# A change to a kernel

A Trainium2 kernel in Tile for eight cores. Each change is traced through the code before it is run; then its result is given, and at the end why.

## The inputs

From the reference program:

~~~python
kernel_name = 'mk_conv_seq_d2_conv_nchw64_9b43a4'
~~~

The reference program's inputs, by name, type and shape, before any split over the cores:

~~~text
x: bfloat16 [8, 64, 64, 64]
L0_conv_g_w: bfloat16 [32, 64]
L0_conv_g_b: bfloat16 [32]
L0_conv_theta_w: bfloat16 [32, 64]
L0_conv_theta_b: bfloat16 [32]
L0_conv_phi_w: bfloat16 [32, 64]
L0_conv_phi_b: bfloat16 [32]
L0_conv_W_w: bfloat16 [64, 32]
L0_conv_W_b: bfloat16 [64]
L0_conv_Wz1_w: bfloat16 [64, 32]
L0_conv_Wz1_b: bfloat16 [64]
L0_conv_mb: bfloat16 [32, 256]
L1_conv_weight: bfloat16 [64, 64]
~~~

## The kernel

This version passes the check below. Lines that stand in the diff are not repeated here, as marked.

~~~python
import concourse.bass as bass
import concourse.tile as tile
from concourse import mybir
from concourse.masks import make_identity
BF = mybir.dt.bfloat16
# ... lines 6 to 18 stand in the diff
def kernel(tc, ins, outs):
    nc = tc.nc
# ... lines 21 to 289 stand in the diff
        nc.tensor.matmul(pf[0:1, 0:1], gsum[:], onecol[:], start=True, stop=True)
        nc.vector.tensor_copy(fr[0:1, 0:1], pf[0:1, 0:1])
# ... lines 292 to 360 stand in the diff
~~~

## The check

Each version is built for the chip and then run in the instruction-level simulator with its race detector on. The run must end, and the outputs must be finite and agree with the reference within bounds. A version can fail by a data race, a semaphore race, a deadlock, NaN or inf, wrong values, a read of memory that it has not written, or a refusal by the build. The simulator fills memory that was never written with NaN and refuses most reads of bytes that still belong to an earlier tile. Tile gives a tile its slot at its first write; tiles of one tag take their slots in the order in which the code first writes them, while other ready work may be reordered; a deadlock over slots is found when the kernel is built.

## Change 1, to the kernel above

~~~diff
--- before.py
+++ after.py
@@ -6,13 +6,16 @@
 F32 = mybir.dt.float32
 AF = mybir.ActivationFunctionType
 OP = mybir.AluOpType
+AX = mybir.AxisListType
 C = 64
 N = 4096
 CI = 32
 NT = 8
 NJ = 32
-G = 3
+K2 = 85.0
+DL = -92.0
 LO, HI = 1e-20, 1e25
+BLO, BHI = 15.0, 175.0
 FORCE = 0
 def input_shard_spec():
     return {"x": (("core_a", "core_b", "hbm"), None, None, None)}
@@ -21,269 +24,443 @@
     out = outs[0]
     groups = [list(range(8))]
     scale = float(CI) ** -0.5
+    bufs = {"e3": 6, "e2": 14, "es": 10, "et": 2}
     with (
         tc.sbuf_pool(name="const", bufs=1) as cp,
         tc.sbuf_pool(name="work", bufs=2) as wp,
-        tc.sbuf_pool(name="epool", bufs=4) as ep,
-        tc.psum_pool(name="ps", bufs=2) as ps,
+        tc.sbuf_pool(name="epool", bufs=2) as ep,
+        tc.psum_pool(name="ps3", bufs=1) as ps3,
+        tc.psum_pool(name="ps2", bufs=1) as ps2,
         tc.psum_pool(name="pacc", bufs=1) as pacc,
-        tc.psum_pool(name="pm", bufs=1) as pm,
+        tc.psum_pool(name="pm", bufs=2) as pm,
     ):
         xin = ins["x"].rearrange("b c h w -> (b c) (h w)")
         col = lambda n: ins[n].rearrange("(c o) -> c o", o=1)
-        ttb = cp.tile([32, 65], BF, name="ttb")
-        ppb = cp.tile([32, 65], BF, name="ppb")
-        xq = cp.tile([128, N], BF, name="xq")
-        nc.scalar.dma_start(out=ttb[:, 0:64], in_=ins["L0_conv_theta_w"][:, :])
-        nc.sync.dma_start(out=ppb[:, 0:64], in_=ins["L0_conv_phi_w"][:, :])
-        nc.scalar.dma_start(out=ttb[:, 64:65], in_=col("L0_conv_theta_b"))
-        nc.sync.dma_start(out=xq[0:64, 0:512], in_=xin[:, 0:512])
-        nc.scalar.dma_start(out=xq[0:64, 512:1024], in_=xin[:, 512:1024])
-        nc.sync.dma_start(out=xq[0:64, 1024:2560], in_=xin[:, 1024:2560])
+        tw = cp.tile([32, 65], BF, name="tw")
+        pw = cp.tile([32, 65], BF, name="pw")
+        xs = cp.tile([65, N], BF, name="xs")
+        YX = cp.tile([128, N], BF, name="YX")
+        mbs = cp.tile([128, 256], BF, name="mbs")
         mbc = cp.tile([32, 256], BF, name="mbc")
-        nc.scalar.dma_start(out=ppb[:, 64:65], in_=col("L0_conv_phi_b"))
-        nc.scalar.dma_start(out=mbc[:], in_=ins["L0_conv_mb"][:, :])
-        nc.sync.dma_start(out=xq[0:64, 2560:4096], in_=xin[:, 2560:4096])
-        wg = cp.tile([96, 64], BF, name="wg")
-        gw = cp.tile([64, 32], BF, name="gw")
+        wg = cp.tile([32, 64], BF, name="wg")
+        w2 = cp.tile([128, 64], BF, name="w2")
+        wwst = cp.tile([64, 64], BF, name="wwst")
+        bst = cp.tile([128, 4], BF, name="bst")
+        ident = cp.tile([128, 128], BF, name="ident")
+        onecol = cp.tile([128, 1], BF, name="onecol")
+        warm = cp.tile([128, 1], F32, name="warm")
+        nc.sync.dma_start(out=tw[:, 0:64], in_=ins["L0_conv_theta_w"][:, :])
+        nc.scalar.dma_start(out=pw[:, 0:64], in_=ins["L0_conv_phi_w"][:, :])
+        nc.sync.dma_start(out=xs[0:64, 0:512], in_=xin[:, 0:512])
+        nc.scalar.dma_start(out=tw[:, 64:65], in_=col("L0_conv_theta_b"))
+        nc.scalar.dma_start(out=pw[:, 64:65], in_=col("L0_conv_phi_b"))
+        nc.sync.dma_start(out=xs[0:64, 512:1536], in_=xin[:, 512:1536])
+        nc.sync.dma_start(out=wg[:], in_=ins["L0_conv_g_w"][:, :])
+        nc.sync.dma_start(out=xs[0:64, 1536:2560], in_=xin[:, 1536:2560])
+        nc.sync.dma_start(out=xs[0:64, 2560:N], in_=xin[:, 2560:N])
+        nc.sync.dma_start(out=mbs[96:128, :], in_=ins["L0_conv_mb"][:, :])
+        nc.sync.dma_start(out=mbc[:], in_=ins["L0_conv_mb"][:, :])
+        nc.vector.memset(warm[:], 0.0)
+        nc.vector.memset(xs[64:65, 0:512], 1.0)
+        nc.scalar.activation(warm[:], warm[:], AF.Exp)
+        make_identity(nc, ident[:])
+        nc.gpsimd.memset(xs[64:65, 512:1536], 1.0)
+        nc.gpsimd.memset(xs[64:65, 1536:N], 1.0)
+        vg = cp.tile([128, NJ, 33], BF, name="vg")
         vmb = cp.tile([128, 2, 33], BF, name="vmb")
-        wwst = cp.tile([64, 64], BF, name="wwst")
-        w1 = cp.tile([64, 64], BF, name="w1")
-        bst = cp.tile([128, 8], BF, name="bst")
-        nc.gpsimd.dma_start(out=wg[0:32, :], in_=ins["L0_conv_g_w"][:, :])
-        nc.gpsimd.dma_start(out=wwst[:, 0:32], in_=ins["L0_conv_W_w"][:, :])
-        nc.gpsimd.dma_start(out=wwst[:, 32:64], in_=ins["L0_conv_Wz1_w"][:, :])
-        nc.sync.dma_start(out=w1[:], in_=ins["L1_conv_weight"][:, :])
-        for r in range(2):
-            nc.sync.dma_start(out=bst[r * 64:(r + 1) * 64, 2:3], in_=col("L0_conv_W_b"))
-            nc.sync.dma_start(out=bst[r * 64:(r + 1) * 64, 3:4], in_=col("L0_conv_Wz1_b"))
-        nc.sync.dma_start(out=bst[0:32, 4:5], in_=col("L0_conv_g_b"))
-        warm = cp.tile([128, 1], F32, name="warm")
-        nc.vector.memset(warm[:], 0.0)
-        nc.scalar.activation(warm[:], warm[:], AF.Exp)
-        nc.vector.memset(xq[64:128, 0:512], 1.0)
-        nc.vector.memset(xq[64:128, 512:N], 1.0)
-        lu = cp.tile([64, 128], BF, name="lu")
-        kb = cp.tile([128, 256], BF, name="kb")
-        U = cp.tile([128, N], BF, name="U")
-        lb = cp.tile([32, 128], BF, name="lb")
-        pw = pm.tile([128, 512], F32, name="pmt2", tag="pm")
-        nc.tensor.matmul(pw[0:64, 0:65], ppb[:, 0:64], ttb[:], start=True, stop=True)
-        nc.vector.tensor_copy(lu[:, 0:64], pw[0:64, 0:64])
-        nc.vector.tensor_scalar(lu[:, 64:128], pw[0:64, 64:65].to_broadcast([64, 64]), 1.0 / 64, None, OP.mult)
-        def u_step(t, p, eng):
-            nc.tensor.matmul(p, lu[:], xq[0:64, t * 512:(t + 1) * 512], start=True, stop=True)
-        def u_evac(t, p, eng):
-            sl = slice(t * 512, (t + 1) * 512)
-            if eng == "v":
-                nc.vector.tensor_copy(U[:, sl], p)
-            else:
-                nc.scalar.copy(U[:, sl], p)
-        onecol = cp.tile([128, 1], BF, name="onecol")
-        nc.gpsimd.memset(onecol[:], 1.0)
-        ident = cp.tile([128, 128], BF, name="ident")
-        make_identity(nc, ident[:])
-        for k in range(0, 8, 3):
-            pt = ps.tile([128, G * 512], F32, name="st", tag="s")
-            for b, t in enumerate(range(k, min(8, k + 3))):
-                u_step(t, pt[:, b * 512:(b + 1) * 512], None)
-            for b, t in enumerate(range(k, min(8, k + 3))):
-                u_evac(t, pt[:, b * 512:(b + 1) * 512], "v" if t % 3 != 1 else "s")
-        nc.vector.tensor_copy(lb[:, 0:64], ppb[:, 0:64])
-        nc.vector.tensor_scalar(lb[:, 64:128], ppb[:, 64:65].to_broadcast([32, 64]), 1.0 / 64, None, OP.mult)
-        pk = pm.tile([128, 512], F32, name="pmt2", tag="pm")
-        nc.tensor.matmul(pk[:, 0:256], lb[:], mbc[:], start=True, stop=True)
-        nc.vector.tensor_scalar(kb[:], pk[:, 0:256], scale, None, OP.mult)
-        vg = cp.tile([128, NJ, 33], BF, name="vg")
         nc.gpsimd.memset(vg[:, :, 32:33], 1.0)
         nc.gpsimd.memset(vmb[:, :, 32:33], 1.0)
-        mbT = pm.tile([128, 512], BF, name="pmt", tag="pm")
-        nc.tensor.transpose(mbT[:, 0:32], mbc[:, 0:128], ident[0:32, 0:32])
-        nc.tensor.transpose(mbT[:, 32:64], mbc[:, 128:256], ident[0:32, 0:32])
-        nc.tensor.transpose(mbT[0:64, 64:128], wwst[:], ident[0:64, 0:64])
-        nc.tensor.transpose(mbT[0:64, 128:160], wg[0:32, :], ident[0:32, 0:32])
-        ww = cp.tile([64, 128], BF, name="ww")
-        nc.vector.tensor_copy(gw[:], mbT[0:64, 128:160])
-        nc.vector.tensor_copy(vmb[:, :, 0:32], mbT[:, 0:64].rearrange("p (k c) -> p k c", c=32))
-        nc.vector.tensor_copy(ww[:, 0:64], mbT[0:64, 64:128])
-        nc.vector.tensor_copy(ww[:, 64:128], mbT[0:64, 64:128])
+        nc.gpsimd.memset(onecol[:], 1.0)
+        nc.sync.dma_start(out=wwst[:, 0:32], in_=ins["L0_conv_W_w"][:, :])
+        nc.sync.dma_start(out=wwst[:, 32:64], in_=ins["L0_conv_Wz1_w"][:, :])
+        nc.sync.dma_start(out=YX[64:128, :], in_=xin[:, :])
+        for r in range(2):
+            pr = slice(r * 64, (r + 1) * 64)
+            nc.sync.dma_start(out=w2[pr, :], in_=ins["L1_conv_weight"][:, :])
+            nc.sync.dma_start(out=bst[pr, 0:1], in_=col("L0_conv_W_b"))
+            nc.sync.dma_start(out=bst[pr, 1:2], in_=col("L0_conv_Wz1_b"))
+        nc.sync.dma_start(out=bst[0:32, 2:3], in_=col("L0_conv_g_b"))
+        def bank(dt=F32, name="pmt2"):
+            return pm.tile([128, 512 if dt == F32 else 1024], dt, name=name, tag="pm")
+        TH = cp.tile([128, N], BF, name="TH")
+        PH = cp.tile([128, N], BF, name="PH")
+        lt = cp.tile([65, 128], BF, name="lt")
+        lp = cp.tile([65, 128], BF, name="lp")
+        eye4 = ident[0:32, 0:32].rearrange("p (r c) -> p r c", r=1).to_broadcast([32, 4, 32])
+        p = bank()
+        nc.tensor.matmul(p[0:65, 0:128].rearrange("p (r c) -> p r c", r=4), tw[:], eye4, start=True, stop=True)
+        nc.vector.tensor_copy(lt[:], p[0:65, 0:128])
+        p = bank()
+        nc.tensor.matmul(p[0:65, 0:128].rearrange("p (r c) -> p r c", r=4), pw[:], eye4, start=True, stop=True)
+        nc.vector.tensor_copy(lp[:], p[0:65, 0:128])
+        nc.vector.memset(lp[64:65, 0:96], 0.0)
+        def proj(dst, w, t, eng):
+            sl = slice(t * 512, (t + 1) * 512)
+            p = bank()
+            nc.tensor.matmul(p[:], w[:], xs[:, sl], start=True, stop=True)
+            if eng == "s":
+                nc.scalar.copy(dst[:, sl], p[:])
+            else:
+                nc.vector.tensor_copy(dst[:, sl], p[:])
+        gw = cp.tile([64, 32], BF, name="gw")
+        def values(t):
+            p = bank()
+            for j in range(4):
+                jj = t * 4 + j
+                nc.tensor.matmul(p[:, j * 32:(j + 1) * 32], xs[0:64, jj * 128:(jj + 1) * 128], gw[:], start=True, stop=True)
+            nc.vector.tensor_copy(vg[:, t * 4:(t + 1) * 4, 0:32], p[:, 0:128].rearrange("p (j c) -> p j c", c=32))
+        proj(TH, lt, 0, "s")
+        proj(PH, lp, 0, "v")
+        wz = cp.tile([128, 128], BF, name="wz")
+        bf = cp.tile([128, 4], F32, name="bf")
+        zbias = bf[:, 1:2]
+        def setup_g():
+            p = bank(BF, "pmt")
+            nc.tensor.transpose(p[0:64, 0:32], wg[:], ident[0:32, 0:32])
+            nc.vector.tensor_copy(gw[:], p[0:64, 0:32])
+        def setup_m():
+            p = bank(BF, "pmt")
+            nc.tensor.transpose(p[:, 0:32], mbc[:, 0:128], ident[0:32, 0:32])
+            nc.tensor.transpose(p[:, 32:64], mbc[:, 128:256], ident[0:32, 0:32])
+            nc.tensor.transpose(p[0:64, 64:128], wwst[:], ident[0:64, 0:64])
+            nc.vector.tensor_scalar(mbs[96:128, :], mbs[96:128, :], scale, None, OP.mult)
+            nc.vector.tensor_copy(vmb[:, :, 0:32], p[:, 0:64].rearrange("p (k c) -> p k c", c=32))
+            for h in range(2):
+                nc.vector.tensor_copy(wz[0:64, h * 64:(h + 1) * 64], p[0:64, 64:128])
+        def setup_b():
+            p = bank()
+            nc.tensor.matmul(p[:, 0:1], wz[0:32, :], bst[0:32, 2:3], start=True, stop=True)
+            nc.vector.tensor_add(bf[:, 0:1], bst[:, 0:1], bst[:, 1:2])
+            nc.vector.tensor_add(bf[:, 1:2], bf[:, 0:1], p[:, 0:1])
         for h in range(2):
-            pg = pm.tile([128, 512], F32, name="pmt2", tag="pm")
-            for j in range(16):
-                jj = h * 16 + j
-                nc.tensor.matmul(pg[:, j * 32:(j + 1) * 32], xq[0:64, jj * 128:(jj + 1) * 128], gw[:], start=True, stop=True)
-            nc.vector.tensor_copy(vg[:, h * 16:(h + 1) * 16, 0:32], pg[:].rearrange("p (j c) -> p j c", c=32))
-        pb = pm.tile([128, 512], F32, name="pmt2", tag="pm")
-        bf = cp.tile([128, 8], F32, name="bf")
-        nc.tensor.matmul(pb[:, 0:1], ww[0:32, :], bst[0:32, 4:5], start=True, stop=True)
-        nc.vector.tensor_add(bf[:, 2:3], bst[:, 2:3], bst[:, 3:4])
-        nc.vector.tensor_add(bf[:, 3:4], bf[:, 2:3], pb[:, 0:1])
-        zbias = bf[:, 3:4]
-        ident2 = cp.tile([64, 128], BF, name="ident2")
-        nc.gpsimd.tensor_copy(ident2[:, 0:64], ident[0:64, 0:64])
-        nc.gpsimd.tensor_copy(ident2[:, 64:128], ident[0:64, 0:64])
-        negone = cp.tile([64, 64], BF, name="negone")
-        nc.gpsimd.memset(negone[:], -1.0 / 64)
+            nc.gpsimd.tensor_copy(wz[64:128, h * 64:(h + 1) * 64], ident[64:128, 64:128])
+        neg = cp.tile([128, 128], BF, name="neg")
+        nc.gpsimd.memset(neg[:], -1.0 / 128)
         zd = cp.tile([128, N], BF, name="zd")
         zk = cp.tile([128, N], BF, name="zk")
         zq = cp.tile([128, N], BF, name="zq")
-        nc.gpsimd.memset(zk[64:128, :], 1.0)
+        nc.gpsimd.memset(zk[64:96, :], 1.0)
+        nc.gpsimd.memset(zq[96:128, :], 1.0)
+        sel = cp.tile([128, 1], BF, name="sel")
+        nc.gpsimd.memset(sel[:], 0.0)
+        nc.gpsimd.memset(sel[64:96, :], 1.0)
+        half = cp.tile([128, 64], BF, name="half")
+        nc.gpsimd.tensor_scalar(half[:], w2[:], 0.5, None, OP.mult)
+        wcol = cp.tile([128, NJ], F32, name="wcol")
+        cacc = cp.tile([128, NT, 260], F32, name="cacc")
         vc = cp.tile([128, NJ, 65], BF, name="vc")
         nc.gpsimd.memset(vc[:, :, 64:65], 1.0)
         every = cp.tile([128, NT, 8, 260], BF, name="every")
         mine = cp.tile([128, NT, 260], BF, name="mine")
         nc.gpsimd.memset(mine[:, NT - 1, 256:260], 0.0)
-        lall = cp.tile([128, NT, 12], F32, name="lall")
-        state = {}
-        def scoresA(t, tiles):
-            st = ps.tile([128, G * 512], F32, name="st", tag="s")
-            qs = slice(t * 512, (t + 1) * 512)
-            for b, (kind, j) in enumerate(tiles):
+        wbias = cp.tile([128, 1], F32, name="wbias")
+        nc.gpsimd.memset(wbias[:], 0.5 * (DL - K2))
+        lab = cp.tile([128, NT, 8], F32, name="lab")
+        lcc = cp.tile([128, NT, 4], F32, name="lcc")
+        ball = cp.tile([128, NT, 4], F32, name="ball")
+        okf = cp.tile([128, 4], F32, name="okf")
+        cur = [0]
+        live = {k: 0 for k in bufs}
+        citems = []
+        chains = []
+        mustrun = {}
+        class Buf:
+            def __init__(self, tag, shape, refs):
+                while live[tag] >= bufs[tag]:
+                    assert citems or mustrun, tag
+                    if citems:
+                        citems.pop(0)[2]()
+                    else:
+                        k = min(mustrun)
+                        for _, f in mustrun.pop(k):
+                            f()
+                live[tag] += 1
+                self.tag, self.refs = tag, refs
+                self.t = ep.tile(shape, BF, name=tag, tag=tag, bufs=bufs[tag])
+            def done(self, k=1):
+                self.refs -= k
+                if self.refs == 0:
+                    live[self.tag] -= 1
+        def score_tile(width):
+            if width == 3:
+                return ps3.tile([128, 1536], F32, name="st3", tag="s3")
+            return ps2.tile([128, 1024], F32, name="st2", tag="s2")
+        acc_of = {}
+        def emit_A(n, tiles, width):
+            e = Buf("e%d" % width, [128, width * 512], len(tiles))
+            st = score_tile(width)
+            for b, (t, j) in enumerate(tiles):
                 o = st[:, b * 512:(b + 1) * 512]
-                lhs = kb if kind == "b" else U
-                nc.tensor.matmul(o, lhs[:, j * 128:(j + 1) * 128], xq[:, qs], start=True, stop=True)
-            return st
-        def scoresC(t, tiles):
-            st = ps.tile([128, G * 512], F32, name="st", tag="s")
-            for b, (kind, j) in enumerate(tiles):
-                nc.tensor.matmul(st[:, b * 512:(b + 1) * 512], zk[:, j * 128:(j + 1) * 128], zq[:, t * 512:(t + 1) * 512],
-                                 start=True, stop=True)
-            return st
-        def expo(st, n):
-            e = ep.tile([128, G * 512], BF, name="e", tag="e")
-            nc.scalar.activation(e[:, 0:n * 512], st[:, 0:n * 512], AF.Exp)
-            return e
-        def pv(key, e, tiles, last):
-            ph, t = key
-            if key not in state:
-                state[key] = pacc.tile([128, 512], F32, name="acc", tag="acc")
-                first = True
-            else:
-                first = False
-            acc = state[key]
-            for b, (kind, j) in enumerate(tiles):
-                for it in range(4):
-                    lhs = e[:, b * 512 + it * 128: b * 512 + (it + 1) * 128]
-                    if ph == "A":
-                        off = it * 66 + (33 if kind == "b" else 0)
-                        rhs, w = (vmb[:, j, :] if kind == "b" else vg[:, j, :]), 33
-                    else:
-                        off, rhs, w = it * 65, vc[:, j, :], 65
-                    nc.tensor.matmul(acc[:, off:off + w], lhs, rhs, start=first, stop=last and b == len(tiles) - 1,
-                                     skip_group_check=True)
-                    first = False
+                qs = slice(t * 512, (t + 1) * 512)
+                if j >= NJ:
+                    nc.tensor.matmul(o, mbs[96:128, (j - NJ) * 128:(j - NJ + 1) * 128], PH[96:128, qs], start=True, stop=True,
+                                     tile_position=(96, 0))
+                else:
+                    r = slice(b * 32, b * 32 + 32)
+                    nc.tensor.matmul(o, PH[r, j * 128:(j + 1) * 128], TH[r, qs], start=True, stop=True, tile_position=(b * 32, 0))
+            w = len(tiles) * 512
+            nc.scalar.activation(e.t[:, 0:w], st[:, 0:w], AF.Exp)
+            def run():
+                for b, (t, j) in enumerate(tiles):
+                    first = t not in acc_of
+                    if first:
+                        acc_of[t] = pacc.tile([128, 512], F32, name="acc", tag="acc")
+                    for it in range(4):
+                        off = it * 66 + (33 if j >= NJ else 0)
+                        nc.tensor.matmul(acc_of[t][:, off:off + 33], e.t[:, b * 512 + it * 128: b * 512 + (it + 1) * 128],
+                                         vmb[:, j - NJ, :] if j >= NJ else vg[:, j, :],
+                                         start=first, stop=j == NJ + 1, skip_group_check=True)
+                        first = False
+                    e.done()
+                    if j == NJ + 1:
+                        f = epiA(t)
+                        f[0]()
+                        chains.append([cur[0] + 2, [(264, f[1], 2), (300, f[2], 2), (300, f[3], 2), (250, f[4], 1)]])
+            mustrun.setdefault(n + LAG, []).append((100 * len(tiles), run))
+            return 240 + 160 * len(tiles)
         def epiA(t):
-            acc = state[("A", t)]
-            av = acc[:, 0:264].rearrange("p (i k c) -> p (i k) c", i=4, c=33)
+            av = acc_of[t][:, 0:264].rearrange("p (i k c) -> p (i k) c", i=4, c=33)
             yy = wp.tile([128, 4, 64], BF, name="yy")
-            YY = wp.tile([64, 512], BF, name="YY")
-            zsq = wp.tile([64, 512], BF, name="zsq")
+            zsq = wp.tile([128, 512], BF, name="zsq")
             qs = slice(t * 512, (t + 1) * 512)
             def s0():
                 rl = wp.tile([128, 8, 1], F32, name="rl")
-                nc.vector.tensor_copy(lall[:, t, 0:8], av[:, :, 32])
+                nc.vector.tensor_copy(lab[:, t, :], av[:, :, 32])
                 nc.vector.reciprocal(rl[:], av[:, :, 32:33])
                 nc.vector.tensor_tensor(yy[:].rearrange("p i (k c) -> p (i k) c", c=32), av[:, :, 0:32],
                                         rl[:].to_broadcast([128, 8, 32]), OP.mult)
             def s1():
-                p = pm.tile([128, 512], BF, name="pmt", tag="pm")
+                p = bank(BF, "pmt")
                 for it in range(4):
                     nc.tensor.transpose(p[0:64, it * 128:(it + 1) * 128], yy[:, it, :], ident[:])
-                nc.vector.tensor_copy(YY[:], p[0:64, :])
+                nc.vector.tensor_copy(YX[0:64, qs], p[0:64, 0:512])
             def s2():
-                p = pm.tile([128, 512], F32, name="pmt2", tag="pm")
-                nc.tensor.matmul(p[:], ww[:], YY[:], start=True, stop=False)
-                nc.tensor.matmul(p[:], ident2[:], xq[0:64, qs], start=False, stop=True)
+                p = bank()
+                nc.tensor.matmul(p[:], wz[:], YX[:, qs], start=True, stop=True)
                 nc.vector.tensor_scalar(zd[:, qs], p[:], zbias, None, OP.add)
                 nc.gpsimd.tensor_copy(zk[0:64, qs], zd[0:64, qs])
                 nc.gpsimd.tensor_copy(zq[0:64, qs], zd[0:64, qs])
-                nc.vector.tensor_mul(zsq[:], zd[0:64, qs], zd[0:64, qs])
+                nc.vector.tensor_mul(zsq[:], zd[:, qs], zd[:, qs])
             def s3():
-                p = pm.tile([128, 512], F32, name="pmt2", tag="pm")
-                nc.tensor.matmul(p[64:128, :], negone[:], zsq[:], start=True, stop=True)
-                nc.vector.tensor_copy(zq[64:128, qs], p[64:128, :])
+                p = bank()
+                nc.tensor.matmul(p[:], neg[:], zsq[:], start=True, stop=True)
+                nc.vector.tensor_copy(zq[64:96, qs], p[64:96, :])
+                nc.vector.tensor_copy(zk[96:128, qs], p[96:128, :])
             def s4():
-                p = pm.tile([128, 512], F32, name="pmt2", tag="pm")
+                p = bank()
                 for it in range(4):
                     j = t * 4 + it
-                    nc.tensor.matmul(p[:, it * 64:(it + 1) * 64], zd[0:64, j * 128:(j + 1) * 128], w1[:], start=True, stop=True)
+                    nc.tensor.matmul(p[:, it * 64:(it + 1) * 64], zd[:, j * 128:(j + 1) * 128], half[:], start=True, stop=True)
+                    nc.tensor.matmul(p[:, 256 + it:257 + it], zq[:, j * 128:(j + 1) * 128], sel[:], start=True, stop=True)
                 nc.vector.tensor_copy(vc[:, t * 4:(t + 1) * 4, 0:64], p[:, 0:256].rearrange("p (j c) -> p j c", c=64))
+                nc.vector.tensor_copy(ball[:, t, :], p[:, 256:260])
+                nc.scalar.activation(wcol[:, t * 4:(t + 1) * 4], ball[:, t, :], AF.Exp, bias=wbias[:], scale=-0.5)
+                new_units(t)
             return [s0, s1, s2, s3, s4]
-        def send(t, n):
-            with tc.collective(replica_groups=groups, shared_outs=[every[:, t]], sems=1) as cc:
-                (recv,) = cc.sems
-                inc = cc.remote_dma_broadcast_einops(every[:, t, :, 0:n], mine[:, t, 0:n], remote_sem=recv,
-                                                     repeat="R p f -> S p R f")
-                cc.wait_inc(recv, inc, acquire=[every[:, t]])
+        cqueue = []
+        got = {t: 0 for t in range(NT)}
+        pend = []
+        class Unit:
+            def __init__(self, t, u, sym):
+                self.t, self.u, self.sym = t, u, sym
+                self.e = [None] * 4
+                self.d = [None] * 4
+        def new_units(t):
+            if t < NT - 1:
+                us = [Unit(t, t, False)] + [Unit(t, u, True) for u in range(t)]
+            else:
+                us = [Unit(u, t, False) for u in range(t)] + [Unit(t, u, False) for u in range(t + 1)]
+            for v in us:
+                for k in range(4):
+                    cqueue.append([cur[0] + 2, v, k])
+        def emit_C(n, tiles, width):
+            sym = tiles[0][0].sym
+            kk = 128 if sym else 96
+            e = Buf("e%d" % width, [128, width * 512], sum(5 if sym else 1 for _ in tiles))
+            st = score_tile(width)
+            for b, (v, k) in enumerate(tiles):
+                j = v.u * 4 + k
+                nc.tensor.matmul(st[:, b * 512:(b + 1) * 512], zk[0:kk, j * 128:(j + 1) * 128],
+                                 zq[0:kk, v.t * 512:(v.t + 1) * 512], start=True, stop=True)
+            w = len(tiles) * 512
+            nc.scalar.activation(e.t[:, 0:w], st[:, 0:w], AF.Exp, bias=K2 if sym else DL)
+            ready = []
+            for b, (v, k) in enumerate(tiles):
+                v.e[k] = (e, b)
+                if not sym:
+                    v.d[k] = (e, b)
+                if k == 3:
+                    ready.append(v)
+            def scale_e():
+                for b, (v, k) in enumerate(tiles):
+                    if v.d[k] is None:
+                        d = Buf("es", [128, 512], 1)
+                        w = wcol[:, v.u * 4 + k:v.u * 4 + k + 1]
+                        if v.d[k] is None:
+                            nc.vector.tensor_scalar(d.t[:], e.t[:, b * 512:(b + 1) * 512], w, w, OP.mult, OP.mult)
+                            v.d[k] = (d, 0)
+                            e.done()
+            if sym:
+                for v, k in tiles:
+                    v.fix = getattr(v, "fix", []) + [scale_e]
+                mustrun.setdefault(n + LAG, []).append((0, scale_e))
+            for v in ready:
+                items(v, n + LAG)
+            return 263 * len(tiles) + 109
+        def add(t, p):
+            got[t] += 1
+            if got[t] == 1:
+                nc.vector.tensor_copy(cacc[:, t, :], p[:, 0:260])
+            elif got[t] < NT:
+                nc.vector.tensor_tensor(cacc[:, t, :], p[:, 0:260], cacc[:, t, :], OP.add)
+            else:
+                f = epiC(t, p)
+                f[0]()
+                chains.append([cur[0] + 1, [(140, f[1], 1), (0, f[2], 1)]])
+        def items(v, ready):
+            def direct():
+                if v.sym:
+                    for f in v.fix:
+                        f()
+                p = bank()
+                for k in range(4):
+                    d, b = v.d[k]
+                    for it in range(4):
+                        nc.tensor.matmul(p[:, it * 65:(it + 1) * 65], d.t[:, b * 512 + it * 128: b * 512 + (it + 1) * 128],
+                                         vc[:, v.u * 4 + k, :], start=k == 0 and it == 0, stop=k == 3, skip_group_check=True)
+                    d.done()
+                add(v.t, p)
+            et = []
+            def trans(h):
+                if h == 0:
+                    et.append(Buf("et", [128, 4, 512], 1))
+                pt = bank(BF, "pmt")
+                for i in range(2):
+                    it = h * 2 + i
+                    for k in range(4):
+                        e, b = v.e[k]
+                        nc.tensor.transpose(pt[:, i * 512 + k * 128: i * 512 + (k + 1) * 128],
+                                            e.t[:, b * 512 + it * 128: b * 512 + (it + 1) * 128], ident[:])
+                        e.done()
+                for i in range(2):
+                    w = wcol[:, v.t * 4 + h * 2 + i: v.t * 4 + h * 2 + i + 1]
+                    nc.vector.tensor_scalar(et[0].t[:, h * 2 + i, :], pt[:, i * 512:(i + 1) * 512], w, w, OP.mult, OP.mult)
+            def mirrored():
+                p = bank()
+                for it in range(4):
+                    for k in range(4):
+                        nc.tensor.matmul(p[:, k * 65:(k + 1) * 65], et[0].t[:, it, k * 128:(k + 1) * 128],
+                                         vc[:, v.t * 4 + it, :], start=it == 0 and k == 0, stop=it == 3, skip_group_check=True)
+                et[0].done()
+                add(v.u, p)
+            if v.sym:
+                citems.append([ready, 540, lambda: trans(0)])
+                if pend:
+                    citems.append([ready, 540, pend.pop()])
+                citems.append([ready, 540, lambda: trans(1)])
+                citems.append([ready, 540, direct])
+                pend.append(mirrored)
+            else:
+                citems.append([ready, 540, direct])
+                if pend:
+                    citems.append([ready, 540, pend.pop()])
+        def send(cc, t, n):
+            recv = cc.sems[t]
+            inc = cc.remote_dma_broadcast_einops(every[:, t, :, 0:n], mine[:, t, 0:n], remote_sem=recv, repeat="R p f -> S p R f")
+            cc.wait_inc(recv, inc, acquire=[every[:, t]])
             ov = out.rearrange("r c h w -> c r (h w)")
             for a in range(2):
-                (nc.sync if a == 0 else nc.gpsimd).dma_start(
-                    out=ov[:, :, t * 512 + a * 256: t * 512 + (a + 1) * 256], in_=every[a * 64:(a + 1) * 64, t, :, 0:256])
-        def epiC(t):
-            acc = state[("C", t)]
-            av = acc[:, 0:260].rearrange("p (i c) -> p i c", c=65)
+                nc.sync.dma_start(out=ov[:, :, t * 512 + a * 256: t * 512 + (a + 1) * 256],
+                                  in_=every[a * 64:(a + 1) * 64, t, :, 0:256])
+        def in_range(dst, src, n, lo, hi):
+            ok = wp.tile([128, 64], F32, name="ok")
+            nc.vector.tensor_scalar(ok[:, 0:n], src, lo, None, OP.is_ge)
+            nc.vector.scalar_tensor_tensor(ok[:, 0:n], src, hi, ok[:, 0:n], OP.is_le, OP.mult)
+            nc.vector.tensor_reduce(dst, ok[:, 0:n], AX.X, OP.min)
+        sent = [0]
+        def epiC(t, acc):
             yo = wp.tile([128, 2, 2, 64], BF, name="yo")
             def s0():
+                sm = wp.tile([128, 260], F32, name="csum")
+                nc.vector.tensor_tensor(sm[:], acc[:, 0:260], cacc[:, t, :], OP.add)
+                av = sm[:].rearrange("p (i c) -> p i c", c=65)
                 rl = wp.tile([128, 4, 1], F32, name="rlc")
-                nc.vector.tensor_copy(lall[:, t, 8:12], av[:, :, 64])
-                if t == NT - 1:
-                    ok = wp.tile([128, NT * 12], F32, name="ok")
-                    lf = lall[:].rearrange("p t k -> p (t k)")
-                    nc.vector.tensor_scalar(ok[:], lf, LO, None, OP.is_ge)
-                    nc.vector.scalar_tensor_tensor(ok[:], lf, HI, ok[:], OP.is_le, OP.mult)
-                    with nc.allow_low_precision("0 or 1"):
-                        nc.vector.tensor_reduce(mine[:, t, 256:257], ok[:], mybir.AxisListType.X, OP.min)
                 nc.vector.reciprocal(rl[:], av[:, :, 64:65])
                 for a in range(2):
                     nc.vector.tensor_tensor(yo[:, :, a, :], av[:, 2 * a:2 * a + 2, 0:64],
                                             rl[:, 2 * a:2 * a + 2].to_broadcast([128, 2, 64]), OP.mult)
+                nc.vector.tensor_copy(lcc[:, t, :], av[:, :, 64])
+                if t == NT - 1:
+                    in_range(okf[:, 2:3], lcc[:].rearrange("p t k -> p (t k)"), NT * 4, 1e-38, 1e36)
+                    with nc.allow_low_precision("0 or 1"):
+                        nc.vector.tensor_reduce(mine[:, t, 256:257], okf[:, 0:3], AX.X, OP.min)
             def s1():
-                p = pm.tile([128, 512], BF, name="pmt", tag="pm")
+                p = bank(BF, "pmt")
                 for h in range(2):
                     nc.tensor.transpose(p[:, h * 128:(h + 1) * 128], yo[:, h].rearrange("p a c -> p (a c)"), ident[:])
                 for a in range(2):
                     pr = slice(a * 64, (a + 1) * 64)
-                    nc.vector.tensor_tensor(mine[pr, t, 0:256], p[pr, 0:256], zd[pr, t * 512 + a * 256: t * 512 + (a + 1) * 256], OP.add)
+                    nc.vector.tensor_tensor(mine[pr, t, 0:256], p[pr, 0:256],
+                                            zd[pr, t * 512 + a * 256: t * 512 + (a + 1) * 256], OP.add)
             def s2():
-                send(t, 260 if t == NT - 1 else 256)
+                send(cc, t, 260 if t == NT - 1 else 256)
             return [s0, s1, s2]
-        def phase(ph, t):
-            tl = ([("b", 0), ("b", 1)] + [("a", j) for j in range(NJ)]) if ph == "A" else [("c", j) for j in range(NJ)]
-            ng = -(-len(tl) // G)
-            sizes = [len(tl) // ng + (1 if g < len(tl) % ng else 0) for g in range(ng)]
-            res, o = [], 0
-            for g, s in enumerate(sizes):
-                res.append((ph, t, tl[o:o + s], g == ng - 1))
-                o += s
-            return res
-        order = []
-        for t in range(NT):
-            order.append(("A", t))
-            if t == NT - 1:
-                for u in range(NT):
-                    order.append(("C", u))
-        seq = [g for p in order for g in phase(*p)]
-        agenda = {}
         LAG = 2
-        es = {}
-        for n in range(len(seq) + LAG + 8):
-            if n < len(seq):
-                ph, t, tiles, last = seq[n]
-                st = (scoresA if ph == "A" else scoresC)(t, tiles)
-                es[n] = expo(st, len(tiles))
-            m = n - LAG
-            if 0 <= m < len(seq):
-                ph, t, tiles, last = seq[m]
-                pv((ph, t), es.pop(m), tiles, last)
-                if last:
-                    for k, f in enumerate((epiA if ph == "A" else epiC)(t)):
-                        agenda.setdefault(n + k, []).append(f)
-            for f in agenda.pop(n, []):
-                f()
-        for k in sorted(agenda):
-            for f in agenda[k]:
-                f()
-        pf = pm.tile([128, 512], F32, name="pmt2", tag="pm")
+        aq = [(t, j) for t in range(NT) for j in range(NJ + 2)]
+        for n, f in [(0, setup_g), (0, lambda: proj(PH, lp, 1, "v")), (1, lambda: values(0)), (1, lambda: proj(PH, lp, 2, "v")),
+                     (2, lambda: values(1)), (2, lambda: proj(PH, lp, 3, "v")), (3, lambda: values(2)),
+                     (4, lambda: proj(PH, lp, 4, "v")), (4, lambda: values(3)), (5, lambda: proj(PH, lp, 5, "v")), (5, lambda: values(4)),
+                     (6, lambda: proj(PH, lp, 6, "v")), (7, lambda: values(5)), (8, lambda: proj(PH, lp, 7, "v")),
+                     (8, lambda: values(6)), (9, lambda: values(7)), (10, setup_m), (11, setup_b)] + [
+                     (9 + 2 * t, lambda t=t: proj(TH, lt, t, "v")) for t in range(1, NT)]:
+            mustrun.setdefault(n, []).append((430, f))
+        credit = 0.0
+        n = 0
+        with (
+            tc.collective(replica_groups=groups, shared_outs=[every[:]], sems=8) as cc,
+            tc.manual_schedule(engines={mybir.EngineType.PE, mybir.EngineType.Activation, mybir.EngineType.DVE}),
+        ):
+            checked = False
+            while aq or cqueue or citems or chains or mustrun or pend:
+                cur[0] = n
+                width = 3 if n % 2 == 0 else 2
+                ntile = 0
+                can_c = bool(cqueue) and cqueue[0][0] <= n
+                if aq and (width == 3 or not can_c):
+                    tiles, aq = aq[:width], aq[width:]
+                    credit -= emit_A(n, tiles, width)
+                    ntile = len(tiles)
+                elif can_c:
+                    tiles = []
+                    while cqueue and len(tiles) < width and cqueue[0][0] <= n and (not tiles or cqueue[0][1].sym == tiles[0][0].sym):
+                        q = cqueue.pop(0)
+                        tiles.append((q[1], q[2]))
+                    credit -= emit_C(n, tiles, width)
+                    ntile = len(tiles)
+                credit = min(credit + (ntile * 427 + 51 if ntile else 500), 1200)
+                for cost, f in mustrun.pop(n, []):
+                    f()
+                    credit -= cost
+                for c in list(chains):
+                    if c[0] <= n:
+                        cost, f, gap = c[1].pop(0)
+                        f()
+                        credit -= cost
+                        c[0] = n + gap
+                        if not c[1]:
+                            chains.remove(c)
+                while citems and citems[0][0] <= n and credit > 0:
+                    cost, f = citems.pop(0)[1:]
+                    f()
+                    credit -= cost
+                if pend and not aq and not cqueue and not citems:
+                    citems.append([n + 1, 540, pend.pop()])
+                if not checked and not aq and got[0] == NT:
+                    checked = True
+                    in_range(okf[:, 0:1], lab[:].rearrange("p t k -> p (t k)"), NT * 8, LO, HI)
+                    in_range(okf[:, 1:2], ball[:].rearrange("p t k -> p (t k)"), NT * 4, -BHI, -BLO)
+                n += 1
+        pf = bank()
         fr = cp.tile([1, 8], mybir.dt.int32, name="fr")
         gsum = cp.tile([128, 1], BF, name="gsum")
         nc.vector.tensor_reduce(gsum[:], every[:, NT - 1, :, 256], mybir.AxisListType.X, OP.min)
@@ -292,69 +469,73 @@
         good = nc.values_load(fr[0:1, 0:1], min_val=0, max_val=128)
         with tc.If(good < 128 + FORCE):
             fin = zk
-            def attend(q, nk, kp, keys, vals, w, acc):
+            def attend(q, nk, keys, vals, w, acc):
                 mx = wp.tile([128, 9], F32, name="mx")
                 ks = min(512, nk)
                 nch = nk // ks
                 for k in range(nch):
-                    p = ps.tile([128, G * 512], F32, name="st", tag="s")
-                    nc.tensor.matmul(p[:, 0:ks], q, keys[0:kp, k * ks:(k + 1) * ks], start=True, stop=True)
+                    p = score_tile(2 + k % 2)
+                    nc.tensor.matmul(p[:, 0:ks], q, keys[:, k * ks:(k + 1) * ks], start=True, stop=True)
                     nc.vector.tensor_reduce(mx[:, k:k + 1], p[:, 0:ks], mybir.AxisListType.X, OP.max)
                 nc.vector.tensor_reduce(mx[:, 8:9], mx[:, 0:nch], mybir.AxisListType.X, OP.max)
                 nc.vector.tensor_scalar(mx[:, 8:9], mx[:, 8:9], -1.0, None, OP.mult)
                 for k in range(nch):
-                    p = ps.tile([128, G * 512], F32, name="st", tag="s")
-                    nc.tensor.matmul(p[:, 0:ks], q, keys[0:kp, k * ks:(k + 1) * ks], start=True, stop=True)
-                    e = ep.tile([128, G * 512], BF, name="e", tag="e")
+                    p = score_tile(2 + k % 2)
+                    nc.tensor.matmul(p[:, 0:ks], q, keys[:, k * ks:(k + 1) * ks], start=True, stop=True)
+                    e = ep.tile([128, 1536], BF, name="e3", tag="e3", bufs=bufs["e3"])
                     nc.scalar.activation(e[:, 0:ks], p[:, 0:ks], AF.Exp, bias=mx[:, 8:9])
-                    pt = pm.tile([128, 512], BF, name="pmt", tag="pm")
+                    pt = bank(BF, "pmt")
                     for b in range(ks // 128):
                         nc.tensor.transpose(pt[:, b * 128:(b + 1) * 128], e[:, b * 128:(b + 1) * 128], ident[:])
-                    et = ep.tile([128, G * 512], BF, name="e", tag="e")
+                    et = ep.tile([128, 1536], BF, name="e3", tag="e3", bufs=bufs["e3"])
                     nc.vector.tensor_copy(et[:, 0:ks], pt[:, 0:ks])
                     for b in range(ks // 128):
                         j = k * (ks // 128) + b
                         nc.tensor.matmul(acc[:, 0:w], et[:, b * 128:(b + 1) * 128], vals[:, j, :], start=j == 0, stop=j == nk // 128 - 1)
             with tc.For_i(0, NJ, 1) as i:
                 qs = bass.ds(i * 128, 128)
-                xt = wp.tile([128, 128], BF, name="xt")
+                xt = wp.tile([128, 2, 128], BF, name="xt")
+                yx = wp.tile([128, 128], BF, name="yx")
                 yv = wp.tile([128, 64], BF, name="yv")
-                nc.vector.tensor_copy(xt[:], xq[:, qs])
-                for h, (nk, keys, vals) in enumerate([(N, U, vg), (256, kb, vmb)]):
+                nc.vector.tensor_copy(xt[:, 0, :], TH[:, qs])
+                nc.vector.tensor_copy(xt[:, 1, :], PH[:, qs])
+                nc.vector.tensor_copy(yx[64:128, :], YX[64:128, qs])
+                for h, (q, nk, keys, vals) in enumerate([(xt[0:32, 0, :], N, PH[0:32, :], vg),
+                                                         (xt[96:128, 1, :], 256, mbs[96:128, :], vmb)]):
                     acc = pacc.tile([128, 512], F32, name="acc", tag="acc")
-                    attend(xt[:], nk, 128, keys, vals, 33, acc)
+                    attend(q, nk, keys, vals, 33, acc)
                     rl = wp.tile([128, 1], F32, name="rs")
                     nc.vector.reciprocal(rl[:], acc[:, 32:33])
                     nc.vector.tensor_scalar(yv[:, h * 32:(h + 1) * 32], acc[:, 0:32], rl[:], None, OP.mult)
-                p = pm.tile([128, 512], BF, name="pmt", tag="pm")
+                p = bank(BF, "pmt")
                 nc.tensor.transpose(p[0:64, 0:128], yv[:], ident[:])
-                yt = wp.tile([64, 128], BF, name="yt")
-                nc.vector.tensor_copy(yt[:], p[0:64, 0:128])
-                p = pm.tile([128, 512], F32, name="pmt2", tag="pm")
-                nc.tensor.matmul(p[:, 0:128], ww[:], yt[:], start=True, stop=False)
-                nc.tensor.matmul(p[:, 0:128], ident2[:], xt[0:64, :], start=False, stop=True)
+                nc.vector.tensor_copy(yx[0:64, :], p[0:64, 0:128])
+                p = bank()
+                nc.tensor.matmul(p[:, 0:128], wz[:], yx[:], start=True, stop=True)
                 zt = wp.tile([128, 128], BF, name="zt")
                 nc.vector.tensor_scalar(zt[:], p[:, 0:128], zbias, None, OP.add)
                 nc.vector.tensor_copy(zd[:, qs], zt[:])
-                p = pm.tile([128, 512], F32, name="pmt2", tag="pm")
-                nc.tensor.matmul(p[:, 0:64], zt[0:64, :], w1[:], start=True, stop=True)
+                p = bank()
+                nc.tensor.matmul(p[:, 0:64], zt[:], half[:], start=True, stop=True)
                 nc.vector.tensor_copy(vc[:, bass.ds(i, 1), 0:64], p[:, 0:64].rearrange("p (o c) -> p o c", o=1))
             with tc.For_i(0, NJ, 1) as i:
                 qs = bass.ds(i * 128, 128)
                 zt = wp.tile([128, 128], BF, name="zt")
                 nc.vector.tensor_copy(zt[:], zd[:, qs])
                 acc = pacc.tile([128, 512], F32, name="acc", tag="acc")
-                attend(zt[0:64, :], N, 64, zd, vc, 65, acc)
+                attend(zt[0:64, :], N, zd[0:64, :], vc, 65, acc)
                 rl = wp.tile([128, 1], F32, name="rs")
                 nc.vector.reciprocal(rl[:], acc[:, 64:65])
                 y2 = wp.tile([128, 2, 64], BF, name="y2")
                 for h in range(2):
                     nc.vector.tensor_scalar(y2[:, h, :], acc[:, 0:64], rl[:], None, OP.mult)
-                p = pm.tile([128, 512], BF, name="pmt", tag="pm")
+                p = bank(BF, "pmt")
                 nc.tensor.transpose(p[:, 0:128], y2[:].rearrange("p h c -> p (h c)"), ident[:])
                 nc.vector.tensor_tensor(fin[:, qs], p[:, 0:128], zt[:], OP.add)
             for t in range(NT):
                 for a in range(2):
                     pr = slice(a * 64, (a + 1) * 64)
                     nc.vector.tensor_copy(mine[pr, t, 0:256], fin[pr, t * 512 + a * 256:t * 512 + (a + 1) * 256])
-                send(t, 256)
+            with tc.collective(replica_groups=groups, shared_outs=[every[:]], sems=8) as cc:
+                for t in range(NT):
+                    send(cc, t, 256)
~~~

### Trace

1. Hunk by hunk.
   - Constants: `G` goes; `AX`, `K2`, `DL`, `BLO`, `BHI` come.
   - Pools: scores split into `ps3` (3 banks) and `ps2` (2 banks); `pm` gets bufs=2; `epool` has tags e3/e2/es/et with 6/14/10/2 slots.
   - Loads: `xs` with a ones row at partition 64, `YX`, and `mbs` at partitions 96:128.
   - Projections: `TH` and `PH` replace `U` and `kb`.
   - Phase A: row-tiled K=32 scores.
   - Phase C: symmetric units with `wcol`, transposes and `cacc`.
   - Sends: one collective with 8 semaphores, under `tc.manual_schedule` for PE, Activation and DVE.
   - Fallback: new operands and a second collective.

2. PSUM space. `st3` is 1536 fp32 = 3 banks and `st2` is 2. `acc` is 1 and `pm` is 2 × 2048 B (512 fp32 or 1024 bf16) = 2. The total is 8 of 8, which fits exactly.

3. SBUF space per partition. Seven [·,4096] bf16 tiles give 57344 B. `every` 33280, `cacc` 8320, `vc` 4160, `mine` 4160, `vg` 2112 and about 4 KB of small tiles bring const to about 113 KB. `epool` is 6·3072 + 14·2048 + 10·1024 + 2·4096 = 65536 B. `work` is about 10 KB. The sum is near 190 KB against roughly 208 KiB, so the margin is not close.

4. Projection algebra. `lt[k, r*32+c] = tw[c,k]`, and row 64 holds the bias against the ones row of `xs`, whose three memsets cover 0:512, 512:1536 and 1536:N. `nc.vector.memset(lp[64:65, 0:96], 0.0)` drops the phi bias from the keys, where it is constant per query and cancels in the softmax. Columns 96:128 keep it for the memory queries. Correct.

5. Is `PH`, `TH` or `vg` read before it is written in program order? Two iterations consume 5 tiles.
   - n=1 reads j=4, and proj 1 is emitted at n=0. n=6 reads j=16, with proj 4 at n=4. n=11 reads j=28, with proj 7 at n=8.
   - Values lag by 2: the run of n=0 at n=2 needs `values(0)` from n=1, and that of n=11 at n=13 needs `values(7)` from n=9.
   - `TH` for t=1 comes at n=11 and is first used at n=13. `mbs` scaling and `vmb` at n=10 precede j=32 at n=12.

   Every write comes first.

6. Could row tiles collide in a bank? Each b takes rows b*32 and its own bank `b*512`; a memory tile takes rows 96:128 into that same b's bank alone. The Trainium skill's PSUM page forbids different row tiles in one bank at the same time. Bank b is rewritten only after the Exp has read the previous `st` tile, so the collision does not arise.

7. Accumulator. The first matmul of a t has start=True; the other offsets meet cleared bits and overwrite, as the PSUM page describes. `acc` has one slot: `f[0]()` emits the DVE reads before the next t allocates. No cycle.

8. z and norms. `wz` stacks the weights over two identities, so `YX` gives z+x duplicated in both halves. `neg` = -1/128 over the doubled squares gives -|z|²/64; 32 such rows give -|z|²/2. `zq[64:96]` pairs with ones in `zk[64:96]`, and `zk[96:128]` with ones in `zq[96:128]`. `sel` recovers the rounded -|z|²/2 into `ball`. All rows of `zq` are written before s4.

9. Weights. wcol² = exp(DL − K2 + |k|²/2). The symmetric value exp(qk − |q|²/2 − |k|²/2 + K2) times it equals the direct exp(qk − |q|²/2 + DL). The mirrored use with w of t gives the same form for query u. The exponent ceiling is 85, about 8e36, which is finite in bf16.

10. Contributions. For t<7: one own, t direct, 6−t mirrored and one from unit (t,7), which is 8. For t=7: seven plus one, again 8. `got` therefore reaches NT exactly once, and `cacc` is copied before it is added to.

11. Is `okf[:, 0:2]` written before `epiC(7)` reads it? got[0]=8 falls at unit (0,7). Unit (7,7) is fourteen units later, credit is capped at 1200 and items cost 540, so the end-of-iteration check comes between. `lcc` of the other t closes with units (u,7) and the last mirror, before (7,7).

12. Buffer accounting. A symmetric tile has 5 refs: one in `scale_e` and four transposes. A direct tile has 1.
    - `et`: the previous mirror sits between `trans(0)` and `trans(1)`, so two are live at most, equal to its slots.
    - `es`: can a nested `direct` scale the same tile and leak a slot? Ten full slots with at most 4 from the current unit leave at least 6 with earlier units; FIFO popping frees 4 of those first, so the inner path is not reached.
    - `e2`/`e3`: an incomplete unit holds at most 3 tiles, so some item is poppable.

    Every reader is emitted before the slot's next writer, so in-order engines meet no circular wait.

13. Termination. The tail mirror is taken by `if pend and not aq and not cqueue and not citems`, and the chains drain in the loop condition.

14. Sends. Each t has its own `cc.sems[t]`, used once in the collective, with `acquire=[every[:, t]]` before the output DMA. Only t=7 sends 260 columns, and only its column 256 is read. No second increment reaches a waited value.

15. Operand legality. `bias=K2` is a float immediate, which the ScalarE page allows for the instruction; how the builder represents an unusual constant is not printed, and the code uses a `wbias` tile elsewhere. The fallback matmul from partitions 96:128 has no `tile_position`; the page lists 96 as a legal row start matching the operands. GpSimd touches no PSUM. `p[64:96]` and `p[96:128]` keep their lanes.

16. Weighing. No printed line shows a fault. The riskiest new access is slot reuse of e/es/et under fixed order, closed by the `while live[tag] >= bufs[tag]` loop with FIFO items. The residual risk is a build refusal over float biases or the partition-96 fallback matmul. The forecast is a pass.

Verdict before the run: it passes the check (chance of passing: 66 in 100).

### Result

The version passed the check.

## Why change 1 passed

A near version read memory that it had not written, or went out of bounds:

~~~text
concourse.bass_interp.WorkerFailure: Worker process crashed during simulation: 1 (exit code 1), 2 (exit code 1), 3 (exit code 1), 4 (exit code 1), 5 (exit code 1), 6 (exit code 1), 7 (exit code 1), 8 (exit code 1)
Worker 1 raised RuntimeError: Attempt to read data for sbuf tensor TH_163 (id: 21) accessed memory that's uninitialized
(The other workers' errors are in this exception's `raised`, and on stderr.)
~~~

From that version to this one:

~~~diff
--- before.py
+++ after.py
@@ -413,5 +413,5 @@
                      (6, lambda: proj(PH, lp, 6, "v")), (7, lambda: values(5)), (8, lambda: proj(PH, lp, 7, "v")),
                      (8, lambda: values(6)), (9, lambda: values(7)), (10, setup_m), (11, setup_b)] + [
-                     (12 + t, lambda t=t: proj(TH, lt, t, "v")) for t in range(1, NT)]:
+                     (9 + 2 * t, lambda t=t: proj(TH, lt, t, "v")) for t in range(1, NT)]:
             mustrun.setdefault(n, []).append((430, f))
         credit = 0.0
~~~

The fragile place is the write of each `TH` block against its first score matmul. `emit_A` takes 3 tiles on even n and 2 on odd n, 34 per t. Twelve iterations take 30 tiles, n=12 takes 30 to 32, and n=13 takes 33 and 34. Tile 34 is `(1, 0)`, so `TH[r, qs]` for t=1 is first read at n=13.

Inside an iteration `emit_A` comes before `for cost, f in mustrun.pop(n, [])`, so a projection due at n is emitted after that iteration's scores. `(9 + 2 * t, ...)` puts t=1 at n=11, two iterations ahead.

The near version had `12 + t`, which is n=13, the very iteration of the read. The matmul therefore preceded the projection, with no earlier write to wait for. That is the uninitialized read of `TH_163`: the message names no instruction, but by this count the t=1 block is the only part of `TH` read before its write, and the one line that differs changes only when the `TH` blocks are written. Later blocks had room even there: t=2 begins at tile 68, no earlier than n=27, and its projection was due at n=14.

The deciding rule comes from the code, with the message agreeing: a projection must be emitted in an earlier iteration than its first reader. `tc.manual_schedule` names PE, Activation and DVE, and the failure shows no later write was moved ahead.

On a chip. No chip run of this version is shown, and a pass in the simulator leaves that open.

The trace in hindsight. Step 5 decided it: its n=11 for the t=1 projection and n=13 for its first use both recount correctly, and that is the exact pair the near version broke. It did not state that `mustrun.pop` follows `emit_A` within an iteration, which makes an equal n fatal, and it did not carry `TH` beyond t=1; those blocks have wide margins. The result settles step 15's doubt that the build might refuse `bias=K2` or the fallback matmul from partition 96; whether the fallback arm ran is not printed. Step 15 rested on unprinted builder behaviour. Step 12's slot argument was a bound rather than a full run; the build and run reached the end without a deadlock. Step 13 leaves out the `else` arm of `items`, which queues a waiting mirror behind the next direct unit; the units of t=7 are all direct, so the line that step 13 quotes acts only if the queues run empty before those units arrive.

To carry over. When setup work is spread over numbered iterations of a hand-ordered pipeline, count the iteration of each block's first read and check whether, within one iteration, the reader is emitted before the due work; if so, the write must be due strictly earlier.
